# A change to a kernel

A Trainium2 kernel in raw Bass. Each change is traced through the code before it is run; then its result is given, and at the end why.

## The inputs

The reference program's inputs, by name, type and shape:

~~~text
L0_attn_x: float32 [8, 512, 128]
L0_attn_w_qkv: float32 [128, 384]
L0_attn_w_out: float32 [128, 128]
L0_ffn_router_w: float32 [7, 128]
L0_ffn_w_gate: float32 [7, 128, 512]
L0_ffn_w_up: float32 [7, 128, 512]
L0_ffn_w_down: float32 [7, 512, 128]
L0_ffn_sw_gate: float32 [1, 128, 512]
L0_ffn_sw_up: float32 [1, 128, 512]
L0_ffn_sw_down: float32 [1, 512, 128]
L1_attn_W_qkv: float32 [384, 128]
L1_attn_W_out: float32 [128, 128]
L1_ffn_gate_W: float32 [128, 8]
L1_ffn_gate_b: float32 [8]
L1_ffn_W1: float32 [8, 128, 256]
L1_ffn_b1: float32 [8, 256]
L1_ffn_W2: float32 [8, 256, 128]
L1_ffn_b2: float32 [8, 128]
L1_ffn_ln_gamma: float32 [128]
L1_ffn_ln_beta: float32 [128]
~~~

## The kernel

This version passes the check below. Parts that the changes do not touch are left out, as marked.

~~~python
import struct
from contextlib import ExitStack
import concourse.bass as bass
from concourse import mybir
F32 = mybir.dt.float32
BF16 = mybir.dt.bfloat16
U32 = mybir.dt.uint32
I32 = mybir.dt.int32
ALU = mybir.AluOpType
ACT = mybir.ActivationFunctionType
AX = mybir.AxisListType
P = 128
D = 128
S = 512
B = 8
NT = S // P
# ... lines 17 to 30 left out
EPS = 1e-5
# ... lines 32 to 138 left out
def attention(nc, X, const, w, scratch, causal, due=None, gate=None, routed=None):
# ... lines 140 to 142 left out
    U = 8 if causal else 10
    R = 2 if causal else NT + 1
# ... lines 145 to 154 left out
    with nc.cleanup_on_exit(), ExitStack() as ctx:
# ... lines 156 to 160 left out
        KS = sb("ks", [P, H, S], BF16)
        E = routed.E if causal else sb("e", [P, NE, 2 * S])
# ... lines 163 to 200 left out
        BOTH = sb("both", [P, 2, S])
# ... lines 202 to 204 left out
        ST = ctx.enter_context(nc.psum_tensor(L + "st", [P, 2, 2 * S], F32))
        SM = ctx.enter_context(nc.psum_tensor(L + "sm", [P, 2, S], F32))
        OA = ctx.enter_context(nc.psum_tensor(L + "oa", [P, S], F32))
        MI = ctx.enter_context(nc.psum_tensor(L + "mi", [P, S], F32))
        s_ones = sem("ones")
        s_pad = None if causal else sem("pad")
# ... lines 211 to 220 left out
        s_xt = sem("xt")
# ... lines 222 to 232 left out
        s_st = sem("st")
        s_ex = sem("ex")
        s_tri = sem("tri")
        s_pv = sem("pv")
        s_ev = sem("ev")
# ... lines 238 to 252 left out
        if causal:
            WG, WU, WD, XB, WS, YS, SOURCE, s_in = (routed.WG, routed.WU, routed.WD, routed.XB, routed.WS, routed.YS, routed.SOURCE,
# ... lines 255 to 257 left out
            UP = ST[:, :, :].rearrange("p i (w f) -> p i w f", w=2)
            TX, Y = OA[:, 0:P], MI[:, 0:D]
            s_out = [sem(f"out{q}") for q in range(RING0)]
            s_tx, s_rx, s_up, s_sg, s_h, s_y, s_ys = (sem(n) for n in ("stx", "srx", "sup", "ssg", "sh", "sy", "sys"))
# ... lines 262 to 272 left out
        if gate:
# ... lines 274 to 293 left out
            s_r = sem("gr")
# ... lines 295 to 300 left out
            s_sc = [sem(f"gsc{i}") for i in range(RING1)]
            s_pad = sem("gpad")
# ... lines 303 to 310 left out
        if gate:
            experts = Experts(nc, const, gate, sb, sem, s_r, s_gw, marks, ST, SM, OA, MI, QS, KS, E)
        SLOTS = B * NG
# ... lines 314 to 346 left out
        def slot(n):
# ... lines 348 to 405 left out
            for i in range(U):
# ... lines 407 to 411 left out
                if n and i < CUT and n + 1 < SLOTS:
                    top = [("smax", n + 1, AHEAD + sum(LATE[:i]) + j) for j in range(LATE[i])]
                if n and i >= CUT and n + 2 < SLOTS:
                    top = [("smax", n + 2, sum(EARLY[:i - CUT]) + j) for j in range(EARLY[i - CUT])]
                lead = 1 if causal else 0
                ev += top[:lead] + [("scores", n, i)] + top[lead:] + at.get(i, [])
# ... lines 418 to 424 stand in the diff
        order.append(("ready", 0))
        for n in range(SLOTS):
            order += slot(n)
        rest = [("pv", SLOTS - 1, r) for r in range(R)]
        rest += [("evac", SLOTS - 1), ("sel", SLOTS - 1), ("heads_T", B - 1), ("out_proj", B - 1)]
        if gate:
            b, q = B - 1, len(GROUPS) - 1
# ... lines 432 to 440 stand in the diff
            if b and (name == "values" or not causal):
                return MI[:, :]
            if causal and not b:
                return SM[:, int(name == "rot"), :]
            if name == "xT":
                return MI[:, :]
            if b >= 2:
                return ST[:, int(name == "rot"), S:2 * S]
# ... lines 449 to 464 left out
        def walk(eng, handlers):
            turn = -1
            for e in order:
                turn += e[0] in BANK
                if e[0] == "ready" and eng is nc.tensor:
                    if causal:
                        eng.wait_ge(s_rope, 8)
                    else:
                        eng.wait_ge(s_mark, NT)
                    eng.wait_ge(s_init, 2 * NV)
                    eng.wait_ge(s_ones, NONES)
                if e[0] not in handlers:
                    continue
                own = e[0] in ("proj", "rot", "values") and e[1] == 0
                if e[0] in BANK and eng is nc.tensor and turn and not own:
                    eng.wait_ge(*emptied(turn - 1))
                of = (e[1],) if e[0] in SEQ else (e[1], e[1] % NG, e[1] // NG)
                handlers[e[0]](*of, turn, *e[2:])
# ... lines 483 to 492 left out
        block = ctx.enter_context(nc.Block())
        @block.vector
        def _(dve):
# ... lines 496 to 550 left out
            def smax(n, g, b, turn, j):
                hs, t = j // NT, j % NT
                dve.wait_ge(s_sm, SMU * n + j + 1)
                if causal:
                    if j == 0 and n >= 2:
                        dve.wait_ge(s_ms, 4 * (n - 1))
                    t, first, heads = TILES[j]
# ... lines 558 to 599 left out
            def sel(n, g, b, turn):
# ... lines 601 to 634 left out
            def out_proj(b, turn):
# ... lines 636 to 642 left out
            def ones(b, turn, which, g=0):
# ... lines 644 to 646 left out
            def routed_block(i, turn):
# ... lines 648 to 666 left out
            def g_norm(b, turn):
# ... lines 668 to 685 left out
            def g_logits(b, turn):
# ... lines 687 to 692 left out
            def g_soft(q, turn, part):
                lo, hi = GROUPS[q]
                T = NT * (hi - lo)
# ... lines 696 to 702 left out
                def first(j):
# ... lines 704 to 725 left out
            def g_place(q, turn):
                lo, hi = GROUPS[q]
                T = NT * (hi - lo)
                dve.wait_ge(s_full, turns.index(("g_count", q)) + 1)
                base = gate.BASE[:, (q - 1) % 2]
                AT, EQ = gate.AT[:, :, 0:T, :], gate.EQ[:, :, 0:T, :]
                if q:
                    for b in range(*GROUPS[q - 1]):
                        dve.wait_ge(s_sc[b % RING1], 16 * NT * (b // RING1 + 1))
# ... lines 735 to 742 left out
            def g_early(q, turn, part):
# ... lines 744 to 746 left out
                if next(sooner[0], None):
                    marks["table", SOONER] = st.n
            def finish(b, turn):
                last = (len(GROUPS) - 1) % 2
                dve.wait_ge(s_gc, len(GROUPS))
                marks["padded"] = st(dve.tensor_copy, route.PAD[:, :, :], gate.BASE[:, last, :, :])
                for j in range(2):
                    st(dve.tensor_tensor, gate.COUNT[:, j, :], gate.BASE[:, last, j, :], const["base"], ALU.subtract)
                for _ in route.table(st, dve, 0, gate.COUNT[:, 0, :], USED1 - EARLY1):
# ... lines 756 to 766 stand in the diff
        @block.tensor
        def _(pe):
            def xT(b, turn):
                if not due and b == 0:
                    pe.wait_ge(s_c, 16)
# ... lines 772 to 776 left out
            def lend(b, side, second):
# ... lines 778 to 780 left out
                if b >= 2:
# ... lines 782 to 784 left out
                    pe.wait_ge(s_ex, U * n + 3 + second)
                    lent[second] = now + 1
            stage = [0, 0]
            def proj(b, turn, side):
                if not due and b == 0 and side == 0:
                    pe.wait_ge(s_w, 32)
                pe.wait_ge(s_xt, b + 1)
# ... lines 792 to 795 left out
            def rot(b, turn, side):
                pe.wait_ge(s_xt, b + 1)
# ... lines 798 to 800 left out
            def turn_rows(i):
                pe.wait_ge(s_in[i % QUEUE0], 16 * (i // QUEUE0) + 16)
                if i:
                    pe.wait_ge(s_rx, i)
                pe.transpose(TX, XB[:, i % QUEUE0, 0:D], const["ident"]).then_inc(s_tx, 1)
            loaded_words = {}
            def routed_block(i, turn):
# ... lines 808 to 842 left out
            def smax(n, g, b, turn, j):
# ... lines 844 to 854 left out
                if causal:
                    t, first, heads = TILES[j]
# ... lines 857 to 944 left out
            def sel(n, g, b, turn):
# ... lines 946 to 949 left out
            def heads_T(b, turn):
# ... lines 951 to 954 left out
            def out_proj(b, turn):
# ... lines 956 to 959 left out
            def g_turn(b, turn):
# ... lines 961 to 964 left out
            def g_logits(b, turn):
# ... lines 966 to 972 left out
            def g_count(q, turn):
                pe.wait_ge(s_r, marks["chosen", q])
                T = NT * (GROUPS[q][1] - GROUPS[q][0])
                route.count(pe, counted(T), s_full, 0, T)
            passes = experts.tensor(pe) if gate else ()
            def eblock(i, turn):
# ... lines 979 to 987 stand in the diff
            if gate:
                for _ in passes:
                    pass
        @block.scalar
        def _(act):
            def xT(b, turn):
                if b:
                    act.wait_ge(s_vs, NV * b)
                lay(turn, bank(b, "xT", 0), xnT[:, :], s_xt)
            def norm_rows(b, turn):
                if causal and b >= 2:
                    act.wait_ge(s_shift, b - 1)
                    act.wait_ge(s_xt, b)
# ... lines 1001 to 1028 left out
            def routed_block(i, turn):
# ... lines 1030 to 1063 left out
            def evac(n, g, b, turn):
# ... lines 1065 to 1086 left out
            def heads_T(b, turn):
# ... lines 1088 to 1090 left out
            def g_rows(b, turn):
                act.wait_ge(s_gsh, b + 1)
                room(act, b)
                for t in range(NT):
                    m = act.activation(ROWS[:, b % RING1 * NT + t, 0:D], X[:, b * NT + t, :], ACT.Identity,
                                       bias=gsh[:, b % 2, t:t + 1], scale=grs[:, b % 2, t:t + 1])
                m.then_inc(s_grow, 1)
                act.activation(ROWS[:, rows_of(b), IN_TOKEN].bitcast(U32), const["steps"][:, b * NT:(b + 1) * NT], ACT.Identity,
                               bias=const["row"]).then_inc(s_gtok, 1)
            def g_turn(b, turn):
                act.wait_ge(s_res, b + 1)
                lay(turn, MI[:, :], OT[:, :], s_gxt)
            def g_soft(q, turn, part):
                if part == 0:
# ... lines 1105 to 1115 stand in the diff
                    act.activation(ROWS[:, rows_of(b), IN_W0:IN_W0 + 2],
                                   route.BEST[:, :, k * NT:(k + 1) * NT].rearrange("p j t -> p t j"), ACT.Copy
                                   ).then_inc(s_gwt, 1)
            passes = experts.scalar(act) if gate else ()
# ... lines 1120 to 1130 stand in the diff
        @block.gpsimd
        def _(pool):
            def results(b, turn, t, j):
                if j and t == 0:
                    pool.wait_ge(s_yg[b % 4], 16 * 2 * NT * (b // 4) + (0 if b % 4 < 2 else 16 * NT))
                at = bass.IndirectOffsetOnAxis(ap=due[0][:, j, b * NT + t:b * NT + t + 1], axis=0)
                pool.indirect_dma_start(X[:, b * NT + t, :], None, due[1], at, compute_op=ALU.add
                                        ).then_inc(s_yg[b % 4], 16)
            def routed_block(i, turn):
# ... lines 1140 to 1218 left out
            def ones(b, turn, which, g=0):
# ... lines 1220 to 1250 left out
            def sel(n, g, b, turn):
# ... lines 1252 to 1269 left out
            def loads(part, turn):
                if part == 0:
# ... lines 1272 to 1276 left out
                    pool.memset(gate.B2[:, :, :], 0.0).then_inc(s_gb2, 1)
            def g_norm(b, turn):
# ... lines 1279 to 1281 left out
                pool.tensor_scalar(grs[:, b % 2, :], gmv[:, b % 2, :, 1], EPS, None, ALU.add).then_inc(s_gpow, 1)
# ... lines 1283 to 1285 left out
            def g_beta(b, turn):
# ... lines 1287 to 1293 left out
            def g_put(q, turn):
                pool.wait_ge(s_r, marks["placed", q])
# ... lines 1296 to 1298 left out
            def scatter(b, turn, t):
# ... lines 1300 to 1302 left out
                    pool.wait_ge(s_gtok, b + 1)
                    pool.wait_ge(s_gwt, b + 1)
                    pool.wait_ge(s_gnx, b + 1)
                k = (b - GROUPS[group_of(b)][0]) * NT + t
                at = bass.IndirectOffsetOnAxis(ap=route.IDX[:, 0, k:k + 1], axis=0)
# ... lines 1308 to 1317 stand in the diff
        @block.sync
        def _(sp):
            if not due:
                const["first"](sp, s_x, s_c, s_w)
                const["others"](sp)
            def parts_out(b, turn, side):
# ... lines 1324 to 1336 left out
            def stacks(b, turn, g):
                if b:
                    sp.wait_ge(s_st, U * (NG * (b - 1) + g + 1))
# ... lines 1340 to 1354 left out
            def routed_block(i, turn):
# ... lines 1356 to 1359 left out
            def ones(b, turn, which, g=0):
# ... lines 1361 to 1366 left out
            def rows(n, g, b, turn):
                sp.wait_ge(s_mr, n + 1)
                if n >= NG:
                    sp.wait_ge(s_st, U * (n - NG + 1))
# ... lines 1371 to 1373 left out
            def loads(part, turn):
# ... lines 1375 to 1378 left out
                if part == 1:
                    sp.dma_start(gate.W1[:, :, 0:F1], gate.w1.rearrange("e d h -> d e h")).then_inc(s_gw, 16)
                    sp.dma_start(gate.W1[:, :, F1:FW], gate.b1.rearrange("h (e c) -> h e c", c=HB1)).then_inc(s_gw, 16)
                    sp.wait_ge(s_gb2, 1)
                    sp.dma_start(gate.B2[0:1, :, :], gate.b2.rearrange("(a e) d -> a e d", a=1)).then_inc(s_gw, 16)
                    sp.dma_start(gate.GA[:, :], gate.gamma.partition_broadcast(P)).then_inc(s_gw, 16)
                    sp.wait_ge(s_gz, 3)
                    sp.dma_start(gate.rounds[0][SPARE * P:(SPARE + 1) * P], gate.ZE[:, 0:IN_ROW]).then_inc(s_gw, 16)
                    sp.dma_start(gate.rounds[1][SPARE * P:(SPARE + 1) * P], gate.ZE[:, :]).then_inc(s_gw, 16)
                if part == 2:
                    for side in range(2):
                        sp.wait_ge(s_pt[side], NPT * B)
# ... lines 1391 to 1411 stand in the diff
def constants():
    import numpy as np
    p = np.arange(P)
    big = np.float32(1e30)
    freqs = (1.0 / np.float32(10000.0) ** (np.arange(0, DH, 2, dtype=np.float32) / DH)).astype(np.float32)
    angle = np.outer(freqs[(p % DH) // 2], np.arange(S, dtype=np.float32)).astype(np.float32)
    marks = np.zeros((P, NT), np.float32)
    for i in range(SPLIT):
        marks[MR0 + i:MR0 + NT * SPLIT:SPLIT] = np.eye(NT)
    parts = {
# ... lines 1422 to 1436 left out
        "block": np.tile(np.arange(72, dtype=np.float32), (P, 1)),
# ... lines 1438 to 1443 left out
    at, n = {}, 0
    for name, a in parts.items():
        at[name] = (n, n + a.shape[1])
        n += a.shape[1]
    return np.concatenate([a.astype(np.float32) for a in parts.values()], axis=1), at
def setup(nc, ctx, c_dram, at, x_dram, X, w0qkv, w0out, w1qkv, w1out, w1rot, s_late):
    def sb(name, shape, dt=F32):
        return ctx.enter_context(nc.sbuf_tensor(name, shape, dt))
    const = {}
    C = sb("const", [P, c_dram.shape[1]])
# ... lines 1454 to 1457 left out
    W1 = sb("w1t", [P, 3 * D])
# ... lines 1459 to 1465 left out
    def others(sp):
# ... lines 1467 to 1470 left out
        sp.dma_start(W1[:, :], w1qkv).then_inc(s_late, 16)
# ... lines 1472 to 1474 left out
    def first(sp, s_x, s_c, s_w):
# ... lines 1476 to 1486 left out
NE1 = 8
F1 = 256
HB1 = F1 // P
ROUNDS = 2
BOOST = 0.5
TOP = 8
# ... lines 1493 to 1498 left out
DONE1 = 2 * NT * NE0
BLOCKS1 = 40
USED1 = 39
LATER = 11
# ... lines 1503 to 1511 stand in the diff
ROWS_PLAN = (("g_norm", 10), ("g_shift", 12), ("g_rows", 13), ("g_turn", 14), ("g_logits", 15), ("g_beta", 19))
PAIR_PLAN = ((("g_soft", 21, 0), ("g_soft", 22, 1), ("g_soft", 24, 2), ("g_soft", 27, 3), ("g_soft", 28, 4), ("g_soft", 30, 5), ("g_count", 33), ("g_place", 34), ("g_put", 37)), (39, 43, 47, 48, 48, 50, 53, 55))
SINGLE_PLAN = ((("g_soft", 20, 0), ("g_soft", 21, 1), ("g_soft", 22, 2), ("g_soft", 23, 3), ("g_soft", 25, 4), ("g_soft", 25, 5), ("g_count", 27), ("g_place", 26), ("g_put", 28)), (29, 30, 31, 31))
LOADS_PLAN = (36, 68, 228)
SOONER_GROUP = 2
# ... lines 1517 to 1519 left out
RING = 8
FARBITS = 13
FAR = 1 << FARBITS
FW = F1 + HB1
LOADED = 8
IN_XB = D
IN_TOKEN, IN_W0, IN_W1, IN_NEXT = range(2 * D, 2 * D + 4)
IN_ROW = 2 * D + 4
Z0 = IN_ROW
MID_ROW = Z0 + D
TT = B * NT
CAP = B * S + P
# ... lines 1532 to 1552 left out
class Routing:
    def __init__(self, nc, ctx, name, const, experts, together, blocks, tiles):
        def sb(n, shape, dt=F32):
            return ctx.enter_context(nc.sbuf_tensor(name + n, shape, dt))
        self.const, self.E, self.together, self.N, self.T = const, experts, together, blocks, tiles
# ... lines 1558 to 1563 left out
        self.HB = sb("HB", [P, self.sets, tiles, TOP], BF16)
# ... lines 1565 to 1567 left out
        self.PAD = sb("PAD", [P, self.sets, TOP], U32)
# ... lines 1569 to 1607 left out
    def count(self, pe, PO, sem, lo, hi):
        for i in range(self.sets):
            T = PO.shape[2] - 1
# ... lines 1611 to 1626 left out
    def table(self, st, dve, i, total, N):
        E, const = self.E, self.const
        if i == SOONER:
            st(dve.tensor_tensor, self.CNT[:, :], total, const["base"], ALU.subtract)
        else:
            st(dve.tensor_copy, self.CNT[:, :], total)
        st(dve.tensor_tensor, self.GT[:, :, :], self.CNT[:, :].rearrange("p (e a) -> p e a", a=1).broadcast_to(
            [P, TOP, TT]), across(const["steps"], [P, TOP, TT]), ALU.is_ge if i == SOONER else ALU.is_gt)
        if i == SOONER:
            yield
        st(dve.tensor_reduce, self.NB[:, :], self.GT[:, :, :], AX.X, ALU.add)
        if i == SOONER:
            st(dve.tensor_scalar, self.NB[:, :], self.NB[:, :], -1.0, None, ALU.add)
        elif i == 0:
            st(dve.tensor_tensor, self.NB[:, :], self.NB[:, :], self.TAKEN[:, :], ALU.subtract)
        st(dve.tensor_tensor, self.SQ[:, :, :], across(self.NB[:, :], [P, TOP, TOP]),
           const["upto"].rearrange("p (a e) -> p a e", a=TOP), ALU.mult)
        st(dve.tensor_reduce, self.END[:, :], self.SQ[:, :, :], AX.X, ALU.add)
        st(dve.tensor_tensor, self.BEG[:, :], self.END[:, :], self.NB[:, :], ALU.subtract)
        yield
        st(dve.tensor_tensor, self.K[:, :], const["base_block"], self.BEG[:, :], ALU.subtract)
        if i == SOONER:
            st(dve.tensor_scalar, self.TAKEN[:, :], self.BEG[:, :], -1.0, float(N), ALU.mult, ALU.add)
            st(dve.scalar_tensor_tensor, self.TAKEN[:, :], self.TAKEN[:, :], 0.0, self.NB[:, :], ALU.max, ALU.min)
            yield
        elif i == 0:
            st(dve.tensor_tensor, self.K[:, :], self.K[:, :], self.TAKEN[:, :], ALU.add)
        shape = [P, N, E]
        block = const["block"][:, 0:N].rearrange("p (j a) -> p j a", a=1).broadcast_to(shape)
        GE, ON, RJ = (x[:, 0:N, 0:E] for x in (self.GE, self.ON, self.RJ))
        st(dve.tensor_tensor, GE, block, across(self.END[:, 0:E], shape), ALU.is_ge)
        yield
        st(dve.tensor_tensor, ON, block, across(self.BEG[:, 0:E], shape), ALU.is_ge)
        st(dve.tensor_tensor, ON, ON, GE, ALU.subtract)
        yield
        st(dve.tensor_tensor, RJ, block, across(self.K[:, 0:E], shape), ALU.add)
        st(dve.tensor_tensor, RJ, RJ, ON, ALU.mult)
        yield
        EJ, RB = self.ER[:, 0, 0:N], self.ER[:, 1, 0:N]
        st(dve.tensor_reduce, EJ, GE, AX.X, ALU.add)
        st(dve.tensor_scalar, EJ, EJ, float(TOP - 1), None, ALU.min)
        yield
        st(dve.tensor_reduce, RB, RJ, AX.X, ALU.add)
        st(dve.scalar_tensor_tensor, RB, GE[:, :, E - 1], float(SPARE), RB, ALU.mult, ALU.add)
        n = st(dve.tensor_copy, self.TAB[:, i, :, 0:N], self.ER[:, :, 0:N])
        yield n
class Routed:
    def __init__(self, nc, ctx, const, rows, results):
        def sb(name, shape, dt=F32):
            return ctx.enter_context(nc.sbuf_tensor("a" + name, shape, dt))
        self.rows, self.results = rows, results
# ... lines 1678 to 1685 left out
        at = QUEUE0 * OUT_ROW
        self.XB = self.ROWS[:, 0:at].rearrange("p (q n) -> p q n", n=OUT_ROW)
        self.WS = self.ROWS[:, at:at + 4 * F0].rearrange("p (i w f) -> p i w f", i=2, w=2)
        self.YS = const["w0"][:, :].rearrange("p (q d) -> p q d", d=D)
        self.s_in = [nc.alloc_semaphore(name=f"ain{q}") for q in range(QUEUE0)]
def route_and_share(nc, X, const, routed, SLOT, rows_dram, router, gate, up, down, sgate, sup, sdown):
    WG = routed.WG.rearrange("p (e f) -> p e f", e=NX0)
    WU = routed.WU.rearrange("p (e f) -> p e f", e=NX0)
    WD = routed.WD.rearrange("p (e c d) -> p e c d", e=NX0, c=HB0)
    SOURCE, XB, s_in = routed.SOURCE, routed.XB, routed.s_in
    with nc.cleanup_on_exit(), ExitStack() as ctx:
        def sb(name, shape, dt=F32):
            return ctx.enter_context(nc.sbuf_tensor("a" + name, shape, dt))
        def sem(name):
            return nc.alloc_semaphore(name="a" + name)
        def ps(name, shape):
            return ctx.enter_context(nc.psum_tensor("a" + name, shape, F32))
        route = Routing(nc, ctx, "a", const, NE0, True, BLOCKS0, TT)
        RT = sb("rt", [P, NE0])
        ROWS = sb("rows", [P, 2, TT, OUT_ROW])
        XT = sb("xT", [P, B * S])
# ... lines 1707 to 1713 left out
        BLOCK = sb("block", [P, 2, TT])
        TOKEN = sb("token", [P, 2, TT])
        HL = sb("hl", [P, RING, P])
        HB = sb("hb", [P, RING, BLOCKS0])
# ... lines 1718 to 1722 left out
        HT = sb("ht", [P, 3, S])
        G = ps("g", [P, 2, S])
        U = ps("u", [P, 2, S])
        Y = ps("y", [P, NT * D])
# ... lines 1727 to 1730 left out
        PO = ps("po", [P, S])
        WORDS = PO[:, S - BLOCKS0:S]
        PO = PO[:, 0:(TT + 1) * TOP].rearrange("p (a t e) -> p a t e", a=1, e=TOP)
# ... lines 1734 to 1736 left out
        s_first = sem("first")
# ... lines 1738 to 1744 left out
        s_xt = sem("xt")
        s_rb = sem("rb")
        s_r = sem("r")
# ... lines 1748 to 1753 left out
        s_rows = sem("rows")
        s_gu = sem("gu")
        s_sg = sem("sg")
        s_h = sem("h")
        s_y = sem("y")
# ... lines 1759 to 1761 left out
        marks = {}
# ... lines 1763 to 1836 left out
        def walk(handlers):
            for event in events():
                if event[0] in handlers:
                    handlers[event[0]](*event[1:])
        block = ctx.enter_context(nc.Block())
# ... lines 1842 to 1920 left out
                st(dve.tensor_tensor, route.ON[:, :, :], const["block"][:, 0:BLOCKS0].rearrange("p (j a) -> p j a", a=1)
                   .broadcast_to(shape), across(route.END[:, :], shape), ALU.is_equal)
# ... lines 1923 to 1939 left out
                    dve.tensor_scalar(HB[:, m % RING, :], const["block"][:, 0:BLOCKS0], BLOCK[:, j, t:t + 1], TOKEN[:, j, t:t + 1],
                                      ALU.is_equal, ALU.mult).then_inc(s_hb, 1)
            def hidden(n):
                dve.wait_ge(s_sg, n + 1)
                if n > 2:
                    dve.wait_ge(s_y, n - 2)
                dve.tensor_tensor(HT[:, n % 3, :], SG[:, n % 2, :], U[:, n % 2, :], ALU.mult).then_inc(s_h, 1)
# ... lines 1947 to 1977 left out
        def _(pe):
# ... lines 1979 to 1997 left out
            def count(h):
# ... lines 1999 to 2035 left out
        def _(act):
            def rows(b, j):
                act.wait_ge(s_sh, b + 1)
                for t in range(NT):
                    m = act.activation(ROWS[:, j, b * NT + t, 0:D], X[:, b * NT + t, :], ACT.Identity,
                                       bias=shift[:, b, t:t + 1], scale=rstd[:, b, t:t + 1])
# ... lines 2042 to 2080 left out
class Gate:
    def __init__(self, nc, ctx, const, routed, rounds, goals, gate_w, gate_b, w1, b1, w2, b2, gamma, beta):
        def sb(name, shape, dt=F32):
            return ctx.enter_context(nc.sbuf_tensor("b" + name, shape, dt))
        self.rounds, self.goals, self.gate_w, self.gate_b, self.w1, self.b1, self.w2, self.b2, self.gamma, self.beta = (
            rounds, goals, gate_w, gate_b, w1, b1, w2, b2, gamma, beta)
        self.LATE = routed.LATE
        self.W1 = routed.LATE[:, 0:NE1 * FW].rearrange("p (e f) -> p e f", e=NE1)
        self.W2 = sb("w2", [P, NE1, HB1, D])
        self.B2 = routed.LATE[:, NE1 * FW:NE1 * (FW + D)].rearrange("p (e d) -> p e d", e=NE1)
# ... lines 2091 to 2095 left out
        self.ZE = sb("ze", [P, MID_ROW])
        self.BASE = sb("base", [P, 2, 2, TOP])
        self.COUNT = sb("count", [P, 2, TOP])
        self.AT = sb("at", [P, 2, 2 * NT, TOP])
        self.EQ = sb("eq", [P, 2, 2 * NT, TOP])
        self.route = Routing(nc, ctx, "b", const, NE1, False, BLOCKS1, 2 * NT)
    def sums(self):
        return self.LATE[:, NE1 * (FW + D):NE1 * (FW + 2 * D)].rearrange("p (i s) -> p i s", i=2)
    def early(self):
        both = self.W2[:, :, :, :].rearrange("p e c d -> p (e c d)").rearrange("p (k s n) -> p k s n", k=2, s=2)
# ... lines 2106 to 2109 left out
class Experts:
    def __init__(self, nc, const, gate, sb, sem, s_r, s_gw, marks, ST, SM, OA, MI, QS, KS, E):
        self.nc, self.const, self.gate, self.goals, self.marks = nc, const, gate, gate.goals, marks
        self.s_r, self.s_gw = s_r, s_gw
        K = self.K = 8
        stacks = [x[:, :, :].rearrange("p h s -> p (h s)").bitcast(F32) for x in (QS, KS)]
# ... lines 2116 to 2118 left out
        ends = [0]
        for n in (2 * P, 3 * FW, 2 * HB1 * P):
            ends.append(ends[-1] + n)
        self.XT = flat[:, ends[0]:ends[1]].rearrange("p (i n) -> p i n", i=2)
        self.WS = flat[:, ends[1]:ends[2]].rearrange("p (i n) -> p i n", i=3)
        self.HT = flat[:, ends[2]:ends[3]].rearrange("p (i c n) -> p i c n", i=2, c=HB1)
        self.stats = sb("bstats", [P, 4, 6])
        self.mv = sb("bmv", [P, K, 2])
        self.std = sb("bstd", [P, K])
        self.rstd = sb("brstd", [P, K])
# ... lines 2129 to 2136 stand in the diff
        self.s_h = [sem(f"bsh{c}") for c in range(HB1)]
        self.s_bo, self.s_pad = sem("bsbo"), sem("bspad")
        self.s_bn, self.s_mv, self.s_sd, self.s_rs, self.s_u, self.s_o, self.s_eps, self.s_root = (
            sem("bs" + n) for n in ("bn", "mv", "sd", "rs", "u", "o", "eps", "root"))
    def R(self, i, lo, hi):
        x, at = self.places[i % QUEUE1]
        return x[:, at + lo:at + hi]
    def z0(self, i):
        return self.R(i, Z0, Z0 + D)
# ... lines 2146 to 2152 stand in the diff
            self.gate.route.TAB[0:1, table, k, i:min(i + LOADED, count)], engines=[engine], min_val=0, max_val=below - 1,
            skip_runtime_bounds_check_because="the table is a sum of one-hot terms over experts and regions, clamped"
        )[1]
    def experts(self, engine, segment, i):
        return self.loaded(engine, segment, 0, i, NE1)
# ... lines 2158 to 2185 stand in the diff
            j, k = i - 1, i - 2
# ... lines 2187 to 2193 stand in the diff
                dve.scalar_tensor_tensor(self.z0(m), self.z0(m), mv[:, k % K, 0:1], self.gate.GA[:, :], ALU.subtract,
                                         ALU.mult).then_inc(self.s_u, 1)
            if j < N:
                dve.wait_ge(self.s_z, n + 1)
                dve.bn_stats(stats[:, j % 4, :], self.z0(n)).then_inc(self.s_bn, 1)
# ... lines 2199 to 2204 left out
            if i > 1:
                dve.wait_ge(self.s_rs, k + 1)
                dve.scalar_tensor_tensor(self.z0(m), self.z0(m), rstd[:, k % K:k % K + 1], self.R(m, IN_XB, IN_XB + D),
                                         ALU.mult, ALU.add).then_inc(self.s_o, 1)
    def sync(self, sp):
        Q = QUEUE1
        rows, route = self.gate.rounds, self.gate.route
        for segment in SEGMENTS:
            first, count, table, r = segment
            width = MID_ROW if r else IN_ROW
            for i in range(count):
                n = first + i
                if i % LOADED == 0:
                    if i == 0:
                        sp.wait_ge(self.s_r, self.marks["table", table])
                    regions = self.loaded(mybir.EngineType.SP, segment, 1, i, 1 << RBITS)
                if i == 0 and r:
                    sp.wait_ge(self.s_pad, 16 * NE1)
                    for q in range(Q):
                        sp.wait_ge(self.s_out[q], 16 * len(range(q, first, Q)))
# ... lines 2225 to 2227 left out
                sp.dma_start(self.R(n, 0, width), rows[r][bass.ds(at, P)]).then_inc(self.s_in[n % Q], 16)
                if table == 0 and i % 3 == 2 and i // 3 < NE1:
                    at = sp.value_load(route.PAD[0:1, 1, i // 3:i // 3 + 1], min_val=0, max_val=TOP * CAP - P)
                    sp.dma_start(rows[1][bass.ds(at, P)], self.gate.ZE[:, :]).then_inc(self.s_pad, 16)
            if table == SOONER:
                yield
        for q in range(Q):
            sp.wait_ge(self.s_out[q], 16 * len(range(q, ROUNDS * USED1, Q)))
    def tensor(self, pe):
        N, Q, HB = USED1, QUEUE1, HB1
        XT, WS, HT, UP, Y = self.XT, self.WS, self.HT, self.UP, self.Y
# ... lines 2239 to 2248 stand in the diff
            for i in range(count + 1):
                n = first + i
# ... lines 2251 to 2281 stand in the diff
                n = first + i
                if i + 1 < count:
                    j = n + 1
                    if (i + 1) % LOADED == 0:
                        known = self.experts(mybir.EngineType.Activation, segment, i + 1)
                    if j > 2:
                        act.wait_ge(self.s_y, j - 2)
                    act.copy(WS[:, j % 3, :], W1[:, bass.ds(known[(i + 1) % LOADED] * FW, FW)])
                    if i < 0 and r:
                        act.wait_ge(self.s_eps, 1)
                        act.activation(self.root[:, :], eps[:, :], ACT.Sqrt, bias=eps[:, :]).then_inc(self.s_root, 1)
                    act.wait_ge(self.s_tx, j + 1)
                    act.copy(XT[:, j % 2, :], self.TX(j)).then_inc(self.s_xt, 1)
                if 0 <= i < count:
                    act.wait_ge(self.s_up, n + 1)
                    for c in range(0 if r else 1, HB):
                        act.activation(HT[:, n % 2, c, :], UP[:, n % 2, c, 0:P], ACT.Relu, bias=self.bias(n, c)
                                       ).then_inc(self.s_h[c], 1)
                if r and 0 <= i - 2 < count:
                    j = i - 2
# ... lines 2302 to 2315 stand in the diff
                pool.wait_ge(self.s_bo, i + 1)
            to = IN_TOKEN if r else IN_NEXT
            at = bass.IndirectOffsetOnAxis(ap=self.R(n, to, to + 1).bitcast(U32), axis=0)
# ... lines 2319 to 2324 stand in the diff
    with ExitStack() as ctx:
        X = ctx.enter_context(nc.sbuf_tensor("X", [P, B * NT, D], F32))
        s_late = nc.alloc_semaphore(name="late")
        const, attn0, attn1 = setup(nc, ctx, c, at, x, X, w0qkv, w0out, w1qkv, w1out, w1rot, s_late)
        parts = nc.dram_tensor("qk_parts", [2, 2, COPIES[1] * DH, H, S], BF16).ap()
        attention(nc, X, const, attn0, parts, False)
        rows = nc.dram_tensor("rows_0", [2 * B * S, OUT_ROW], F32).ap()
        results = nc.dram_tensor("results_0", [BLOCKS0 * P, D], F32).ap()
        slots = ctx.enter_context(nc.sbuf_tensor("slots", [P, 2, TT], U32))
        rounds = [nc.dram_tensor(f"rows_{i + 1}", [ROWS1, n], F32).ap() for i, n in enumerate((IN_ROW, MID_ROW))]
# ... lines 2335 to 2343 left out
def kernel(**inputs):
# ... lines 2345 to 2351 left out
    turned = np.ascontiguousarray(arrays["L1_attn_W_qkv"].T)
# ... lines 2353 to 2361 left out
    result = run_bass_kernel_spmd(nc, [arrays], core_ids=[0])
    return result.results[0]["out"]
~~~

## The check

Each version is built for the chip and then run in the instruction-level simulator with its race detector on. The run must end, and the outputs must be finite and agree with the reference within bounds. A version can fail by a data race, a semaphore race, a deadlock, NaN or inf, wrong values, a read of memory that it has not written, or a refusal by the build. The simulator fills memory that was never written with NaN and refuses most reads of bytes that still belong to an earlier tile. The race detector takes semaphore waits and drains, with what follows from them, as order. Queue order serves between TensorE's matmuls and transposes, except in the row-tile case below; on another engine it does not order a compute instruction's write after an earlier compute instruction's read, whatever the distance. It also counts as data races, when nothing orders them, two engines on one PSUM bank and 32-partition quadrant, reads included; two matmuls from different row tiles of one tiling mode into one bank and quadrant; and two Pool instructions in which different Q7 cores both read or both write the same 16 partitions, the cores being counted from each operand's start partition. A wait on an engine's compute instruction covers its earlier compute instructions. Most reads of SBUF or PSUM bytes last written under another tensor's name are refused, padding included.

## Change 1, to the kernel above

~~~diff
--- before.py
+++ after.py
@@ -418,7 +418,7 @@
             return ev
         SEQ = {"block", "pow", "cast", "ones", "marks", "fill", "results", "early", "norm_stats", "norm_rows", "xT", "proj", "rot", "join", "part1", "left1", "part2", "left2",
                "parts_out", "stacks", "values", "vcopy", "heads_T", "out_proj", "loads", "g_norm", "g_shift", "g_rows", "g_turn",
-               "eblock", "g_early", "g_logits", "g_beta", "g_soft", "g_count", "g_place", "g_put", "scatter", "finish"}
+               "eblock", "eloads", "esum", "g_early", "g_logits", "g_beta", "g_soft", "g_count", "g_place", "g_put", "scatter", "finish"}
         BANK = {"xT", "values", "rows", "sel", "heads_T", "out_proj", "g_turn", "g_logits", "g_count"}
         BANK |= set() if causal else {"proj"}
         order = list(prologue_c() if causal else PROLOGUE_W)
@@ -432,9 +432,10 @@
             rest += [("g_norm", b), ("g_shift", b), ("g_rows", b), ("g_turn", b), ("g_logits", b), ("g_beta", b)]
             rest += [("g_soft", q, part) for part in range(6)] + [("g_count", q), ("g_place", q), ("g_put", q)]
             rest += [("scatter", b, t) for t in range(NT)] + [("finish", 0)]
-            for name, i in AMONG:
+            for name, *among in AMONG:
                 k = [e[0] for e in rest].index(name)
-                rest.insert(k, ("eblock", i))
+                rest[k:k] = among
+            rest += [("esum", i) for i in range(SUMMED, EARLY1)]
         order += [e for e in rest if e not in order]
         turns = [e for e in order if e[0] in BANK]
         def bank(b, name, which):
@@ -756,11 +757,11 @@
                     pass
                 marks["table", 0] = st.n
             passes = experts.vector(dve, st) if gate else ()
-            def eblock(i, turn):
+            def esum(i, turn):
                 next(passes)
             walk(dve, dict(block=routed_block, cast=cast, ones=ones, norm_stats=norm_stats, norm_rows=norm_rows, proj=proj, rot=rot, join=join, left1=left1, left2=left2, smax=smax, maxima=maxima,
                            sel=sel, out_proj=out_proj, g_norm=g_norm, g_shift=g_shift, g_logits=g_logits, g_soft=g_soft,
-                           g_place=g_place, finish=finish, g_early=g_early, eblock=eblock))
+                           g_place=g_place, finish=finish, g_early=g_early, esum=esum))
             if gate:
                 for _ in passes:
                     pass
@@ -979,9 +980,8 @@
                 if i == 0:
                     pe.wait_ge(s_ex, U * SLOTS)
                     pe.wait_ge(s_mx, SMU * SLOTS)
+                    pe.wait_ge(s_ev, SLOTS)
                     pe.wait_ge(s_gw, 16 * 7)
-                if i == 1:
-                    pe.wait_ge(s_ev, SLOTS)
                 next(passes)
             walk(pe, dict(block=routed_block, xT=xT, proj=proj, rot=rot, values=values, smax=smax, rows=rows, scores=scores, pv=pv,
                           sel=sel, heads_T=heads_T, out_proj=out_proj, g_turn=g_turn, g_logits=g_logits, g_count=g_count, eblock=eblock))
@@ -1105,11 +1105,6 @@
                     T = NT * (GROUPS[q][1] - GROUPS[q][0])
                     act.wait_ge(s_r, marks["less", q])
                     act.activation(route.V[:, 0:T, :], route.V[:, 0:T, :], ACT.Exp).then_inc(s_gex, 1)
-            def finish(b, turn):
-                act.wait_ge(s_r, marks["padded"])
-                for e in range(1, NE1, 2):
-                    at = act.value_load(route.PAD[0:1, 0, e:e + 1], min_val=0, max_val=TOP * CAP - P)
-                    act.dma_start(gate.rounds[0][bass.ds(at, P)], gate.ZE[:, 0:IN_ROW]).then_inc(s_pad, 16)
             def g_put(q, turn):
                 act.wait_ge(s_r, marks["chosen", q])
                 for k, b in enumerate(range(*GROUPS[q])):
@@ -1120,11 +1115,11 @@
             def eblock(i, turn):
                 if i == 0:
                     act.wait_ge(s_gw, 16 * 7)
-                    act.wait_ge(s_pv, R * SLOTS - 1)
+                    act.wait_ge(s_pv, R * SLOTS)
                 next(passes)
             walk(act, dict(block=routed_block, norm_rows=norm_rows, xT=xT, proj=proj, part1=part1, part2=part2, values=values, marks=ring_marks, maxima=maxima,
                            rows=rows, scores=scores, evac=evac, heads_T=heads_T, g_rows=g_rows, g_turn=g_turn, g_soft=g_soft,
-                           g_put=g_put, finish=finish, eblock=eblock))
+                           g_put=g_put, eblock=eblock))
             if gate:
                 for _ in passes:
                     pass
@@ -1308,10 +1303,10 @@
                 pool.indirect_dma_start(gate.rounds[0], at, ROWS[:, b % RING1 * NT + t, :], None
                                         ).then_inc(s_sc[b % RING1], 16)
             passes = experts.pool(pool) if gate else ()
-            def eblock(i, turn):
+            def esum(i, turn):
                 next(passes)
             walk(pool, dict(block=routed_block, pow=power, proj=proj, ones=ones, results=results, early=early, fill=fill, norm_rows=norm_rows, join=join, left1=left1, left2=left2, vcopy=vcopy, sel=sel, maxima=maxima, scores=scores,
-                            loads=loads, g_norm=g_norm, g_beta=g_beta, g_put=g_put, scatter=scatter, eblock=eblock))
+                            loads=loads, g_norm=g_norm, g_beta=g_beta, g_put=g_put, scatter=scatter, esum=esum))
             if gate:
                 for _ in passes:
                     pass
@@ -1391,21 +1386,22 @@
                     sp.dma_start(gate.W2[:, :, :, :], gate.w2.rearrange("e (c h) d -> h e c d", h=P)).then_inc(s_gw, 16)
             def finish(b, turn):
                 sp.wait_ge(s_r, marks["padded"])
-                for e in range(0, NE1, 2):
-                    at = sp.value_load(route.PAD[0:1, 0, e:e + 1], min_val=0, max_val=TOP * CAP - P)
+                ends = nc.values_load_multi_w_load_instructions(
+                    route.PAD[0:1, 0, 0:NE1], engines=[mybir.EngineType.SP], min_val=0, max_val=TOP * CAP - P,
+                    skip_runtime_bounds_check_because="a region's start and the count of its rows, at most CAP - P")[1]
+                for at in ends:
                     sp.dma_start(gate.rounds[0][bass.ds(at, P)], gate.ZE[:, 0:IN_ROW]).then_inc(s_pad, 16)
                 sp.wait_ge(s_gw, 16 * 7)
                 for i in range(RING1):
                     sp.wait_ge(s_sc[i], 16 * NT * len(range(i, B, RING1)))
                 sp.wait_ge(s_pad, 16 * NE1)
             passes = experts.sync(sp) if gate else ()
-            def eblock(i, turn):
-                if i == 0:
-                    sp.wait_ge(s_st, U * SLOTS)
-                    for b in range(GROUPS[SOONER_GROUP][1] - RING1, GROUPS[SOONER_GROUP][1]):
-                        sp.wait_ge(s_sc[b % RING1], 16 * NT * (b // RING1 + 1))
-                    next(passes)
-            walk(sp, dict(block=routed_block, parts_out=parts_out, ones=ones, stacks=stacks, rows=rows, loads=loads, finish=finish, eblock=eblock))
+            def eloads(i, turn):
+                sp.wait_ge(s_st, U * SLOTS)
+                for b in range(GROUPS[SOONER_GROUP][1] - RING1, GROUPS[SOONER_GROUP][1]):
+                    sp.wait_ge(s_sc[b % RING1], 16 * NT * (b // RING1 + 1))
+                next(passes)
+            walk(sp, dict(block=routed_block, parts_out=parts_out, ones=ones, stacks=stacks, rows=rows, loads=loads, finish=finish, eloads=eloads))
             if gate:
                 for _ in passes:
                     pass
@@ -1503,9 +1499,10 @@
 SOON1 = 4
 QUEUE1 = 16
 SOONER = 2
-EARLY1 = 10
-AMONG = (("evac", 0), ("sel", 1), ("heads_T", 2), ("out_proj", 3), ("g_norm", 4), ("g_norm", 5), ("g_rows", 6), ("g_turn", 7),
-         ("g_logits", 8), ("g_logits", 9), ("g_logits", 10))
+EARLY1 = 12
+SUMMED = 1
+AMONG = (("sel", ("eloads", 0)), ("out_proj", ("eblock", 0)), ("g_norm", ("eblock", 1), ("eblock", 2)), ("g_logits", ("esum", 0)),
+         ("g_count", ("eblock", 3)), ("scatter", *(("eblock", i) for i in range(4, EARLY1 + 2))))
 SEGMENTS = ((0, EARLY1, SOONER, 0), (EARLY1, USED1 - EARLY1, 0, 0), (USED1, USED1, 1, 1))
 RING1 = 3
 GROUPS = ((0, 2), (2, 4), (4, 6), (6, 7), (7, 8))
@@ -2129,8 +2126,11 @@
         self.eps = sb("beps", [P, 1])
         self.root = sb("broot", [P, 1])
         self.UP = ST[:, :, :].rearrange("p i (c s) -> p i c s", c=HB1)
+        self.UP_EARLY = ST[:, :, 0:HB1 * P].rearrange("p i (c s) -> p i c s", c=HB1)
         self.turned = (SM[:, 0, 0:P], MI[:, 0:P])
-        self.Y = (SM[:, 1, 0:D], OA[:, 0:D])
+        self.turned_early = (SM[:, 0, 0:P], SM[:, 1, 0:P])
+        self.sums = (SM[:, 1, 0:D], OA[:, 0:D])
+        self.sums_early = [x[:, k * D:(k + 1) * D] for x in (ST[:, 0, S:2 * S], ST[:, 1, S:2 * S], OA) for k in range(NT)]
         self.s_in = [sem(f"bin{q}") for q in range(QUEUE1)]
         self.s_out = [sem(f"bout{q}") for q in range(QUEUE1)]
         self.s_tx, self.s_xt, self.s_up, self.s_y, self.s_z = (sem("bs" + n) for n in ("tx", "xt", "up", "y", "z"))
@@ -2146,7 +2146,9 @@
     def bias(self, i, c):
         return self.WS[:, i % 3, F1 + c:F1 + c + 1]
     def TX(self, n):
-        return self.turned[0 if n < EARLY1 else n % 2]
+        return (self.turned_early if n < EARLY1 else self.turned)[n % 2]
+    def Y(self, n):
+        return self.sums_early[n] if n < EARLY1 else self.sums[n % 2]
     def loaded(self, engine, segment, k, i, below):
         _, count, table, _ = segment
         return self.nc.values_load_multi_w_load_instructions(
@@ -2158,28 +2160,25 @@
     def vector(self, dve, st):
         Q, K = QUEUE1, self.K
         HT, UP, Y, mv, stats, std, rstd = self.HT, self.UP, self.Y, self.mv, self.stats, self.std, self.rstd
-        for first, count, table, r in SEGMENTS[:2]:
-            later = None
-            if table != SOONER:
-                dve.memset(self.eps[:, :], EPS).then_inc(self.s_eps, 1)
-                later = self.gate.route.table(st, dve, 1, self.gate.COUNT[:, 1, :], USED1)
-            for i in range(count + 1):
-                n = first + i
-                if later:
-                    next(later, None)
-                if i < count:
-                    dve.wait_ge(self.s_up, n + 1)
-                    dve.tensor_scalar(HT[:, n % 2, 0, :], UP[:, n % 2, 0, 0:P], self.bias(n, 0), 0.0, ALU.add,
-                                      ALU.max).then_inc(self.s_h[0], 1)
-                if i > 0:
-                    j = n - 1
-                    x, y = self.R(j, 0, D), Y[j % 2]
-                    dve.wait_ge(self.s_y, j + 1)
-                    dve.scalar_tensor_tensor(self.z0(j), y, self.R(j, IN_W0, IN_W0 + 1), x, ALU.mult, ALU.add
-                                             ).then_inc(self.s_z, 1)
-                    dve.scalar_tensor_tensor(x, y, BOOST, x, ALU.mult, ALU.add).then_inc(self.s_bo, 1)
-                if table == SOONER:
-                    yield
+        def weigh(j):
+            x, y = self.R(j, 0, D), Y(j)
+            dve.wait_ge(self.s_y, j + 1)
+            dve.scalar_tensor_tensor(self.z0(j), y, self.R(j, IN_W0, IN_W0 + 1), x, ALU.mult, ALU.add
+                                     ).then_inc(self.s_z, 1)
+            dve.scalar_tensor_tensor(x, y, BOOST, x, ALU.mult, ALU.add).then_inc(self.s_bo, 1)
+        for j in range(EARLY1):
+            weigh(j)
+            yield
+        dve.memset(self.eps[:, :], EPS).then_inc(self.s_eps, 1)
+        later = self.gate.route.table(st, dve, 1, self.gate.COUNT[:, 1, :], USED1)
+        for n in range(EARLY1, USED1 + 1):
+            next(later, None)
+            if n < USED1:
+                dve.wait_ge(self.s_up, n + 1)
+                dve.tensor_scalar(HT[:, n % 2, 0, :], UP[:, n % 2, 0, 0:P], self.bias(n, 0), 0.0, ALU.add,
+                                  ALU.max).then_inc(self.s_h[0], 1)
+            if n > EARLY1:
+                weigh(n - 1)
         self.marks["table", 1] = st.n
         N = USED1
         for i in range(1, N + 2):
@@ -2187,7 +2186,7 @@
             n, m = N + j, N + k
             if j < N:
                 dve.wait_ge(self.s_y, n + 1)
-                dve.scalar_tensor_tensor(self.z0(n), Y[n % 2], self.R(n, IN_W1, IN_W1 + 1), self.z0(n), ALU.mult, ALU.add
+                dve.scalar_tensor_tensor(self.z0(n), Y(n), self.R(n, IN_W1, IN_W1 + 1), self.z0(n), ALU.mult, ALU.add
                                          ).then_inc(self.s_z, 1)
             if i > 1:
                 dve.wait_ge(self.s_mv, k + 1)
@@ -2239,10 +2238,35 @@
         _, W2, B2 = self.gate.flat()
         def turn_rows(n):
             pe.wait_ge(self.s_in[n % Q], 16 * (n // Q) + 16)
-            if 0 < n < EARLY1:
-                pe.wait_ge(self.s_xt, n)
             pe.transpose(self.TX(n), self.R(n, 0, D), self.const["ident"]).then_inc(self.s_tx, 1)
-        for segment in SEGMENTS:
+        def hidden(n, up):
+            pe.wait_ge(self.s_xt, n + 1)
+            for c in range(HB):
+                m = pe.matmul(up[:, n % 2, c, 0:P], WS[:, n % 3, c * P:(c + 1) * P], XT[:, n % 2, :], start=True, stop=True)
+            m.then_inc(self.s_up, 1)
+        def result(j, e):
+            pe.matmul(Y(j), self.const["ones"], B2[:, bass.ds(e * D, D)], start=True, stop=False)
+            for c in range(HB):
+                pe.wait_ge(self.s_h[c], j + 1)
+                m = pe.matmul(Y(j), HT[:, j % 2, c, :], W2[:, bass.ds(e * HB * D + c * D, D)],
+                              start=False, stop=(c == HB - 1))
+            m.then_inc(self.s_y, 1)
+        pe.wait_ge(self.s_r, self.marks["table", SOONER])
+        known = self.experts(mybir.EngineType.PE, SEGMENTS[0], 0)
+        turn_rows(0)
+        turn_rows(1)
+        yield
+        for n in range(EARLY1 + 1):
+            if n < EARLY1:
+                hidden(n, self.UP_EARLY)
+            if n > 0:
+                if n - 1 and (n - 1) % LOADED == 0:
+                    known = self.experts(mybir.EngineType.PE, SEGMENTS[0], n - 1)
+                result(n - 1, known[(n - 1) % LOADED])
+            if n + 2 < EARLY1:
+                turn_rows(n + 2)
+            yield
+        for segment in SEGMENTS[1:]:
             first, count, table, r = segment
             pe.wait_ge(self.s_r, self.marks["table", table])
             turn_rows(first)
@@ -2251,31 +2275,43 @@
                 if i + 1 < count:
                     turn_rows(n + 1)
                 if i < count:
-                    pe.wait_ge(self.s_xt, n + 1)
-                    for c in range(HB):
-                        m = pe.matmul(UP[:, n % 2, c, 0:P], WS[:, n % 3, c * P:(c + 1) * P], XT[:, n % 2, :],
-                                      start=True, stop=True)
-                    m.then_inc(self.s_up, 1)
+                    if n in (EARLY1, EARLY1 + 1):
+                        pe.wait_ge(self.s_bo, min(NT * (1 + n % 2), EARLY1))
+                    hidden(n, UP)
                 if i > 0:
                     j = n - 1
                     if (i - 1) % LOADED == 0:
                         known = self.experts(mybir.EngineType.PE, segment, i - 1)
-                    e = known[(i - 1) % LOADED]
-                    if j > 1:
+                    if j > EARLY1:
                         pe.wait_ge(self.s_z if j - 2 >= N else self.s_bo, j - 1)
-                    pe.matmul(Y[j % 2], self.const["ones"], B2[:, bass.ds(e * D, D)], start=True, stop=False)
-                    for c in range(HB):
-                        pe.wait_ge(self.s_h[c], j + 1)
-                        m = pe.matmul(Y[j % 2], HT[:, j % 2, c, :], W2[:, bass.ds(e * HB * D + c * D, D)],
-                                      start=False, stop=(c == HB - 1))
-                    m.then_inc(self.s_y, 1)
-                if table == SOONER:
-                    yield
+                    result(j, known[(i - 1) % LOADED])
     def scalar(self, act):
         K, HB = self.K, HB1
         XT, WS, HT, UP, mv, std, eps = self.XT, self.WS, self.HT, self.UP, self.mv, self.std, self.eps
         W1, _, _ = self.gate.flat()
-        for segment in SEGMENTS:
+        def fetch(j, known):
+            if j > 2:
+                act.wait_ge(self.s_h[HB - 1], j - 2)
+            act.copy(WS[:, j % 3, :], W1[:, bass.ds(known[j % LOADED] * FW, FW)])
+            act.wait_ge(self.s_tx, j + 1)
+            act.copy(XT[:, j % 2, :], self.TX(j)).then_inc(self.s_xt, 1)
+        act.wait_ge(self.s_r, self.marks["table", SOONER])
+        known = self.experts(mybir.EngineType.Activation, SEGMENTS[0], 0)
+        fetch(0, known)
+        fetch(1, known)
+        yield
+        for n in range(EARLY1):
+            act.wait_ge(self.s_up, n + 1)
+            for c in range(HB):
+                act.activation(HT[:, n % 2, c, :], self.UP_EARLY[:, n % 2, c, :], ACT.Relu, bias=self.bias(n, c)
+                               ).then_inc(self.s_h[c], 1)
+            if n + 2 < EARLY1:
+                if (n + 2) % LOADED == 0:
+                    known = self.experts(mybir.EngineType.Activation, SEGMENTS[0], n + 2)
+                fetch(n + 2, known)
+            yield
+        yield
+        for segment in SEGMENTS[1:]:
             first, count, table, r = segment
             act.wait_ge(self.s_r, self.marks["table", table])
             for i in range(-1, count + 2):
@@ -2302,14 +2338,10 @@
                     act.wait_ge(self.s_mv, j + 1)
                     act.activation(std[:, j % K:j % K + 1], mv[:, j % K, 1:2], ACT.Sqrt, bias=eps[:, :]
                                    ).then_inc(self.s_sd, 1)
-                if table == SOONER and 0 <= i <= count:
-                    yield
     def pool(self, pool):
         N = USED1
         for n in range(ROUNDS * N):
             r, i = divmod(n, N)
-            if n <= EARLY1:
-                yield
             if r:
                 pool.wait_ge(self.s_o, i + 1)
             else:
@@ -2319,6 +2351,8 @@
             pool.indirect_dma_start(self.goals[r], at, self.z0(n) if r else self.R(n, 0, MID_ROW), None,
                                     bounds_check=B * S - 1 if r else ROWS1 - 1, oob_is_err=False
                                     ).then_inc(self.s_out[n % QUEUE1], 16)
+            if n < EARLY1:
+                yield
 def build(nc, c, x, w0qkv, w0out, router, gate, up, down, sgate, sup, sdown, w1qkv, w1out, gate_w, gate_b, w1, b1, w2, b2,
           gamma, beta, w1rot, out):
     at = constants()[1]
~~~

### Trace

**1. Hunks.**
- `SEQ` gains "eloads" and "esum".
- `AMONG` inserts lists of events; `esum` 1..11 follow `finish`.
- DVE and Pool step on `esum`.
- PE `eblock` 0 now waits for `s_ev`.
- ACT `finish` is removed; its `s_pv` wait rises by 1.
- SP issues all 8 pad DMAs; `eloads` replaces `eblock`.
- `EARLY1` goes from 10 to 12, `SUMMED` = 1.
- New PSUM views: `UP_EARLY`, `turned_early`, `sums_early`.
- `vector`, `tensor`, `scalar` and `pool` are rewritten for blocks 0..11.

**2. Order and banks.** The tail is pv, evac, eloads, sel, heads_T, eb0, out_proj, eb1, eb2, g_norm, g_shift, g_rows, g_turn, esum0, g_logits, g_beta, g_soft, eb3, g_count, g_place, g_put, eb4..eb13, scatter, finish, esum1..11.

`ST[:,0,0:512]` is bank 0, `ST[:,0,S:2S]` bank 1, `ST[:,1]` banks 2 and 3, SM banks 4 and 5, OA bank 6, MI bank 7. `UP_EARLY` uses banks 0 and 2, `turned_early` banks 4 and 5. `sums_early` has 12 entries: Y(0..3) in bank 1, Y(4..7) in bank 3, Y(8..11) in bank 6.

**3. Generator steps.** PE yields 1 + 13 = 14 times for eb0..eb13; eb k runs n = k−1. ACT yields 1 + 12 + 1 = 14. DVE and Pool yield 12 times each for esum0..11. The counts agree.

**4. DVE reads against PE writes in a sums bank.** The Trainium skill, PSUM — Partial Sum Buffer, states that two engines collide on one bank and quadrant even at disjoint columns.
- `weigh(0)` at esum0 reads bank 1 after `s_y>=1`, given by `result(0)` in eb2.
- `result(1)` writes bank 1 in eb3 with no `s_bo` wait. Does something else order it?
- On PE, `g_logits` precedes eb3 and is followed by `g_count`. PE `g_logits` waits on `emptied` of g_turn, an ACT copy, which does not cover DVE's `weigh(0)`. The `g_count` waits, `emptied(turn - 1)` and `marks["chosen", q]`, would cover `weigh(0)`, but `rest.insert` semantics put eb3 before `g_count`, so they come too late.
- PE eb3 waits on `s_xt>=3` in `hidden(2)` and `s_h>=2` in `result(1)`, all from ACT. `s_xt>=3` comes from `fetch(2)` in ACT eb1, and `s_h` = 2 from ACT eb2. Both precede anything that depends on esum0.
- ACT `g_soft` waits for `marks["less", q]`, which follows `weigh(0)` on DVE, but PE eb3 waits on no ACT instruction after it. ACT eb3 (n = 2) comes after g_soft and affects PE only from eb4.

**5. PE's g_turn and g_logits.** The remaining route is a wait in PE `g_logits`. Its body, lines 966 to 972, is left out. Since esum0 stands directly before g_logits on DVE, PE would need a DVE increment issued at or after `weigh(0)`. DVE's next event is its own `g_logits`, which consumes PE's logits, so PE `g_logits` cannot wait on it without deadlock. The semaphores `s_z` and `s_bo` belong to `Experts`, and those lines are unchanged by the diff. In the earlier version the Y banks were guarded inside `tensor` by `if j > 1: pe.wait_ge(... s_bo, j - 1)`, which now reads `if j > EARLY1` and lies outside the early loop.

**6. Is the event position as read?** `order += [e for e in rest if e not in order]` drops events already placed by a slot plan. The group of b = 7 is the last and its events follow `out_proj(7)`, so they stay in `rest`. `rest[k:k] = among` inserts before index k, confirming eb3 before g_count. The PE sequence is eb2, g_turn, g_logits, eb3, g_count. The first matmul of `result(1)`, `pe.matmul(Y(j), self.const["ones"], ...)`, writes bank 1 columns 128:256 on all 128 partitions. DVE's two `scalar_tensor_tensor` read bank 1 columns 0:128. Both follow `result(0)`; neither follows the other. DVE reaches esum0 after g_shift; PE reaches eb3 after g_turn, which needs `out_proj` results, and g_logits. No wait connects them: a bank conflict on bank 1.

**7. Later sums.** `weigh(1..11)` follow DVE `finish`, and `weigh(1)` waits only for `s_y>=2`. Are `result(2)` and `result(3)` finished by then? They run in PE eb4 and eb5, after `g_count`. DVE `g_place` waits for `s_full` (g_count), and `finish` waits for `s_gc`, whose incrementer is left out. If that comes from Pool after the scatter, Pool waits for `s_gwt` from ACT `g_put`, which precedes ACT eb4. No printed wait ties DVE to PE eb4..eb13 except `s_y>=j+1`. So `weigh(1)` reading bank 1 is unordered against `result(2)` and `result(3)`, and likewise `weigh(4)` against `result(5)` in bank 3 and `weigh(8)` against `result(9)` in bank 6. This repeats the fault of step 6, subject to the unseen `s_gc`.

**8. ACT and PE on the other banks.**
- `hidden(n)` rewrites `UP_EARLY[n%2]`, read by ACT at n−2. `s_xt>=n+1` comes from `fetch(n)`, issued after those activations, which closes it.
- `turn_rows(n+2)` rewrites TX(n) after `hidden(n)` waited for `s_xt>=n+1`, the copy out of TX(n).
- ACT writes `HT[n%2]` after `s_up>=n+1`; `result(n−2)` precedes `hidden(n)` on PE, so the wait covers it.
- `fetch(j)` overwrites `WS[j%3]` after `s_h[1]>=j−2`, which covers the bias reads of block j−3 and, through `s_up`, its matmuls.
- `XT[j%2]` is rewritten after ACT waited on `s_up>=j−1`.

**9. Hand-over to segment 1.** Full `UP` puts c = 1 in banks 1 and 3. n = 12 waits for `s_bo>=4`, n = 13 for `s_bo>=8`; these match the sums held there. `result(12)` writes bank 5, after `turn_rows(12)` and the `s_xt>=13` wait, which covers the copy of TX(11). `result(13)` writes OA after `s_bo>=12`. All close.

**10. Accumulation and the rest.** A `start=True` on Y(1) clears written-bits of bank 1 but not Y(0)'s data, and group 0 is complete. SP's 8 DMAs give `s_pad` = 128 = `16 * NE1`. SP loads 12 blocks into 16 slots at eloads without waiting for outputs, so no cycle forms. PE eb0 waits for ACT's evac, which is earlier in the order. The loads at n−1 = 8 and n+2 = 8 read `TAB[8:12]`, within count 12.

**11. Weighing.** Counts, indices and the hand-over close, and no deadlock appears. The first fault is the unordered pair on PSUM bank 1: DVE `weigh(0)` reading Y(0) and PE `result(1)` writing Y(1) in eb3. Step 7 adds further pairs of the same kind. The residual doubt is an order through left-out lines. The forecast is a data race by PSUM bank conflict.

Verdict before the run: it fails with a data race (chance of passing: 17 in 100).

### Result

The version failed with a data race.

~~~text
PsumBankConflict: PSUM bank conflict (core 0): PE WRITE(cst) and the earlier DVE READ(cst) both use PSUM bank 1, partitions 0-31, and nothing orders them: the earlier instruction is DVE instruction #2300 and engine PE is only synchronized with DVE instructions through #2298.
Prior Instruction I-14834 : DVE TensorScalarPtr out=[dt.float32@cqs_set:[[4096, 128], [1, 128]]] in=[dt.float32@cst_set+512:[[2048, 128], [1, 128]], 0.5, dt.float32@cqs_set:[[4096, 128], [1, 128]]] op0=AluOpType.mult reverse0=False op1=AluOpType.add reverse1=False apply_transpose=False is_tensor_scalar_addr=False is_scalar_tensor_tensor=True is_tensor_tensor_scan=False negate_second_output=False  update:S[cbsbo]++1
Current Instruction I-23234 :  PE Matmult out=[dt.float32@cst_set+640:[[2048, 128], [1, 128]]] in=[dt.float32@alate_set:R[PE_tmp_23232][[4112, 128], [1, 128]], dt.float32@const_set+128:[[1935, 128], [1, 128]]] start_tensor_calc=True stop_tensor_calc=False tile_size=(128, 128) tile_position=(0, 0) 
~~~

## Trying a fix

Steps 4 and 6 found it: `cst_set+512` is `Y(0)`, read by `weigh(0)` as DVE #2300; `cst_set+640` is `Y(1)`, written by PE, synchronized only through #2298. PE must wait for the early weighing; later weighings must wait for their whole bank's results.

~~~diff
--- before.py
+++ after.py
@@ -2168,4 +2168,6 @@
             dve.scalar_tensor_tensor(x, y, BOOST, x, ALU.mult, ALU.add).then_inc(self.s_bo, 1)
         for j in range(EARLY1):
+            if j >= SUMMED:
+                dve.wait_ge(self.s_y, min(NT * (j // NT + 1), EARLY1))
             weigh(j)
             yield
@@ -2263,4 +2265,6 @@
                 if n - 1 and (n - 1) % LOADED == 0:
                     known = self.experts(mybir.EngineType.PE, SEGMENTS[0], n - 1)
+                if n - 1 == SUMMED:
+                    pe.wait_ge(self.s_bo, SUMMED)
                 result(n - 1, known[(n - 1) % LOADED])
             if n + 2 < EARLY1:
~~~

`s_bo>=1` covers DVE #2300 before `result(1)`; `weigh(0)` needs only `result(0)`, so no cycle forms. From `weigh(1)` on, `s_y` at 4, 8 or 12 finishes each bank first, and the early PE blocks need no later weighing. The new risk is a deadlock through left-out waits, or a hidden fault in the hand-over or the bank of `g_count`; both look unlikely. Chance of passing: 77 in 100.

The patched version passed the check.

The pass confirms that both waits together leave no reported conflict and no deadlock. It tests neither hunk alone: the wait on `s_y` for later sums answers step 7's pairs, which no run showed and which rest on the unseen `s_gc`. The forecast's doubt about the bank of `g_count` guessed at left-out lines. The patch cures the fault and keeps the early `esum`; it gives up overlap of weighing with results in one bank. The patched version was not run on a chip.

## Why change 1 failed

The deciding rule, from the Trainium skill, PSUM — Partial Sum Buffer, and the check: two engines on one bank and quadrant collide even at disjoint columns unless an order keeps them apart. Before the change, neighbouring sums alternated between `SM[:, 1, 0:D]` and `OA[:, 0:D]`, and `if j > 1` guarded each reuse by a wait on `s_bo`, or on `s_z` from j = 41 on. Per that page an overlap on a chip raises `PSUM_COLLISION` and corrupts reads (not run).

The trace in hindsight. Steps 4 to 6 decided it. Step 4's "`rest.insert` semantics" is false: the new code is `rest[k:k] = among`, as step 6 quotes; the position holds. Step 5 rested on the left-out PE `g_logits`; the message settles that no order came from there. Step 7's further pairs rested on the unseen `s_gc` incrementer and were not shown by a run; the patched version's waits for `s_y` 4, 8 and 12 close them.

To carry over. When several matmul results are packed into one PSUM bank, check that each ScalarE or VectorE access is ordered, by waits or by what follows from them, before or after every access of another engine to the same bank and quadrant, and not only after the write of its own result.
